# A change to a kernel

A Trainium2 kernel in raw Bass. Each change is traced through the code before it is run; then its result is given, and at the end why.

## The inputs

From the reference program:

~~~python
kernel_name = 'mk_adj_resnorm_d1_adj_256_44df92'
_drawn_inputs = setup_inputs
def setup_inputs(seed: int = 0):
    np.random.seed(seed)
    _w = jnp.asarray
    def _rec_inputs():
        import jax
        import jax.numpy as jnp
        _gk = jax.random.key(seed)
        x = -0.0005146 + 1 * jax.random.normal(jax.random.fold_in(_gk, 1), (8, 2048, 256), jnp.float32)
        _w = (1.0 + jnp.arange(2048, dtype=jnp.float32)) ** -0.5
        _w = _w / _w.mean()
        _pij = jnp.clip(0.015625 * _w[:, None] * _w[None, :], 0.0, 1.0)
        _a = jax.random.uniform(jax.random.fold_in(_gk, 2), (8, 2048, 2048)) < _pij
        adj = _a.astype(jnp.int32)
        return x, adj
    x, adj = _rec_inputs()
    def _L0_gnn_setup():
        import jax, jax.numpy as jnp
        import numpy as np
        B, N, C, OUT, S = (4, 2048, 256, 256, 25)
        DENSITY = 0.008
        key = jax.random.key(seed)
        kA, kX, kW = jax.random.split(key, 3)
        A = jax.random.bernoulli(kA, DENSITY, (B, N, N)).astype(jnp.int32)
        X = jax.random.normal(kX, (B, N, C), dtype=jnp.float32)
        W = jax.random.normal(kW, (2 * C, OUT), dtype=jnp.float32) * np.float32(1.0 / np.sqrt(2 * C))
        b = jnp.zeros((OUT,), dtype=jnp.float32)
        return {'A': A, 'X': X, 'W': W, 'b': b}
    _L0_gnn_all = _L0_gnn_setup()
    _L0_gnn_in = {k: v for k, v in _L0_gnn_all.items() if k in ('W', 'b', )}
    del _L0_gnn_all
    return {
        "x": x,
        "adj": adj,
        "L0_gnn_W": _L0_gnn_in["W"],
        "L0_gnn_b": _L0_gnn_in["b"],
    }
def setup_inputs(seed=0):
    import zlib
    import numpy as np
    out = dict(_drawn_inputs(seed))
    spreads = {'L0_gnn_b': (0.0, 0.1)}
    factors = {}
    for name, (base, spread) in spreads.items():
        noise = np.random.default_rng([zlib.crc32(name.encode()), seed]).standard_normal(out[name].shape)
        drawn = base * np.exp(spread * noise) if base else spread * noise
        out[name] = jnp.asarray(drawn.astype(out[name].dtype))
    for name, factor in factors.items():
        out[name] = (out[name] * factor).astype(out[name].dtype)
    return out
~~~

## The kernel

This version passes the check below. Parts that the changes do not touch are left out, as marked.

~~~python
from contextlib import ExitStack
import concourse.bass as bass
from concourse import mybir
P = 128
S = 25
PLAN = (
    (12, 4, 3),
    (12, 3, 3, 2, 1, 1, 1, 1),
    (9, 4, 2, 2, 2, 1, 1, 1, 1, 1),
    (8, 4, 2, 2, 1, 1, 1, 1, 1, 1, 1, 1),
    (7, 3, 3, 2, 2, 1, 1, 1, 1, 1, 1, 1),
    (6, 3, 3, 2, 2, 2, 1, 1, 1, 1, 1, 1),
    (7, 3, 2, 2, 2, 2, 1, 1, 1, 1, 1, 1),
    (6, 3, 2, 2, 2, 2, 2, 1, 1, 1, 1, 1),
    (6, 3, 2, 2, 2, 2, 2, 1, 1, 1, 1, 1),
    (6, 3, 2, 2, 2, 2, 2, 1, 1, 1, 1, 1),
    (6, 3, 2, 2, 2, 2, 2, 1, 1, 1, 1, 1),
    (6, 3, 2, 2, 2, 2, 1, 1, 1, 1, 1, 1),
    (5, 3, 2, 2, 2, 2, 2, 1, 1, 1, 1, 1),
    (6, 2, 2, 2, 2, 2, 1, 1, 1, 1, 1, 1),
    (5, 3, 2, 2, 2, 2, 1, 1, 1, 1, 1, 1),
    (5, 2, 2, 2, 2, 2, 1, 1, 1, 1, 1, 1),
)
FAR = 13
MORE = S - FAR
KEPT = 16
UNDER_WAY = 4
WORD = 8
ROUND = 8
MEMBER = 128.0
PARTS = 3
LEAD = 6
PAD = 16
BANK = 512
BASE = 8
LIMITS = 65
HEADS = 3
HEADS_AT = (5, 8, 11, 14)
EPS = 1e-5
BIG = 3.4028234663852886e38
ALU = mybir.AluOpType
ACT = mybir.ActivationFunctionType
AX = mybir.AxisListType
BF16 = mybir.dt.bfloat16
F16 = mybir.dt.float16
F32 = mybir.dt.float32
I32 = mybir.dt.int32
def build(nc, x, x_near, x_both, adj_turned, w, bias, out):
    B, N, C = out.shape
    OUT = w.shape[1]
    TILES = B * N // P
    PG = N // P
    CHUNKS = N // P
    NW = N // WORD
    WPC = P // WORD
    CT = C // P
    KT = w.shape[0] // P
    NEAR = [sum(p) for p in PLAN]
    ROUNDS = [-(-n // ROUND) for n in NEAR]
    ROUND_SUM = sum(ROUNDS)
    ROUND_AT = [sum(ROUNDS[:t]) for t in range(PG)]
    HOTS = max(NEAR)
    NR = max(ROUNDS)
    CH = max(len(p) for p in PLAN)
    CELLS = [[(c, r) for r in range(max(p)) for c in range(len(p)) if p[c] > r] for p in PLAN]
    KINDS = sorted(set(PLAN), reverse=True)
    CELL_RUNS = [(k, sum(min(b, r) for b in p), r, sum(1 for b in p if b > r))
                 for k, p in enumerate(KINDS) for r in range(p[0])]
    FIRST = 2 * BANK // P
    assert len(PLAN) == PG == CHUNKS and CT == 2 and KT == 2 * CT and PG % 8 == 0 and B % 2 == 0 and B >= 4
    assert all(list(p) == sorted(p, reverse=True) for p in PLAN)
    assert FAR < KEPT == 2 * WORD and x_near.shape[2] == CH and HOTS <= P // 4
    assert CH + 2 < PG - 1 and 2 <= min(ROUNDS) and NR <= 3 and FIRST < CH <= FIRST + BANK // P
    x_rows = x.rearrange("b n c -> (b n) c")
    out_tiles = out.rearrange("b (t p) c -> (b t) p c", p=P)
    with ExitStack() as ctx:
        def sb(name, shape, dt):
            return ctx.enter_context(nc.sbuf_tensor(name, shape, dt))
        def ps(name, shape, dt):
            return ctx.enter_context(nc.psum_tensor(name, shape, dt))
        def sem(name):
            return ctx.enter_context(nc.semaphore(name))
# ... lines 83 to 96 left out
        steps = sb("steps", [2 * CHUNKS + 2, CHUNKS], BF16)
        cell_of = sb("cell_of", [LIMITS, len(KINDS), HOTS], BF16)
        ones_col = sb("ones_col", [P, 1], F32)
        ones_b = sb("ones_b", [P, P], BF16)
# ... lines 101 to 105 left out
        w_sb = sb("w_sb", [P, KT, OUT], F32)
        b_row = sb("b_row", [1, OUT], F32)
        b_parts = sb("b_parts", [1, PARTS, OUT], BF16)
        b_stack = sb("b_stack", [PARTS, OUT], BF16)
        adj_sb = sb("adj_sb", [P, 2, N], I32)
        xx_sb = sb("xx_sb", [P, 2, 2 * C], F32)
# ... lines 112 to 119 left out
        low = sb("low", [P, 8], F32)
        val = sb("val", [P, 4, CH * P], F16)
        far = sb("far", [P, 2, CH * P], BF16)
        hot = sb("hot", [P, 2, HOTS * P], BF16)
        got = sb("got", [P, 2, FAR + NR, C], F32)
        got_more = sb("got_more", [P, MORE, C], F32)
        more_max = sb("more_max", [P, C], F32)
        index = sb("index", [P, 4, FAR], I32)
        index_more = sb("index_more", [P, MORE], I32)
        flag = sb("flag", [1, 4], I32)
# ... lines 130 to 139 left out
        result = sb("result", [P, 2, OUT], F32)
        heads = sb("heads", [P, CH, C], F32)
        parts = sb("parts", [P, 2 * CH * PARTS, C], BF16)
        numbered = sb("numbered", [P, NW], F32)
        key = sb("key", [P, 4, NW], F32)
# ... lines 145 to 167 left out
        cells_ready = sem("cells_ready")
        weights_in = sem("weights_in")
        bias_split = sem("bias_split")
        bias_in = sem("bias_in")
        adj_in = [sem(f"adj_in{i}") for i in range(2)]
        x_in = [sem(f"x_in{i}") for i in range(2)]
# ... lines 174 to 177 left out
        heads_begun = sem("heads_begun")
        heads_in = sem("heads_in")
        sign_ready = sem("sign_ready")
        mask_ready = sem("mask_ready")
# ... lines 182 to 193 left out
        far_ready = sem("far_ready")
        bits_ready = sem("bits_ready")
        numbered_ready = sem("numbered_ready")
        key_ready = sem("key_ready")
        first_ready = sem("first_ready")
        over_ready = sem("over_ready")
        index_ready = sem("index_ready")
        flag_ready = sem("flag_ready")
        flag_at_vec = sem("flag_at_vec")
        flag_by_vec = sem("flag_by_vec")
        flag_at_pool = sem("flag_at_pool")
        flag_by_pool = sem("flag_by_pool")
        rows_at_vec = sem("rows_at_vec")
        far_begun = sem("far_begun")
        more_ready = sem("more_ready")
        more_gathered = sem("more_gathered")
        more_done = sem("more_done")
        landed = [sem(f"landed{place}") for place in range(UNDER_WAY)]
        near_ready = sem("near_ready")
        near_used = sem("near_used")
        agg_ready = sem("agg_ready")
        at_ready = sem("at_ready")
        at_moved = sem("at_moved")
        layer_ready = sem("layer_ready")
        y_ready = sem("y_ready")
        mean_ready = sem("mean_ready")
        spread_ready = sem("spread_ready")
        std_ready = sem("std_ready")
        rstd_ready = sem("rstd_ready")
        shift_ready = sem("shift_ready")
        result_ready = sem("result_ready")
        stored = [sem(f"stored{i}") for i in range(2)]
        hi_ready = sem("hi_ready")
        rest_of_hi = sem("rest_of_hi")
        mid_ready = sem("mid_ready")
        rest_of_mid = sem("rest_of_mid")
        lo_ready = sem("lo_ready")
        vec = sem("vec")
        CONST_FILLS = 19 + WORD
        CONST_POOL = CONST_FILLS + 6 + WORD
        def done(T):
            return T + (BASE + 1)
        def rounds_done(g, t, k):
            return g * ROUND_SUM + (ROUND_AT[t] + k + 1 + BASE)
        def chunks_done(g, c):
            return g * CH + (c + 1 + BASE)
        class Tile:
            def __init__(self, pair, u, ahead):
                turn, self.t = divmod(u + ahead, PG)
                self.g = 2 * pair + turn
                self.side = turn % 2
                self.i = self.t % 2
                self.q = self.t % 4
                self.T = 2 * PG * pair + (u + ahead)
                self.before = PG * pair + (u + ahead) // 2
                self.fixed = isinstance(pair, int)
                self.there = not self.fixed or 0 <= self.T < TILES
        def each_step(engine, step):
            for u in range(-LEAD, 1):
                step(0, u)
            with engine.Fori(0, B // 2 - 1) as pair:
                for u in range(1, 2 * PG + 1):
                    step(pair, u)
            for u in range(1, 2 * PG + 1):
                step(B // 2 - 1, u)
        def landed_of(a, n):
            k = a.t * FAR + n
            place = k % UNDER_WAY
            of_graph = len(range(place, PG * FAR, UNDER_WAY))
            return landed[place], (16 * of_graph) * a.g + 16 * (k // UNDER_WAY + 1)
        block = ctx.enter_context(nc.Block())
        @block.sync
        def _(sp):
            def load_adj(a):
                sp.dma_start(adj_sb[:, a.i, :], adj_turned[a.T]).then_inc(adj_in[a.i], 16)
            def load_heads(g, n):
                at = slice(n * HEADS, (n + 1) * HEADS)
                sp.dma_start(heads[:, at, :], x_near[g, :, at, :]).then_inc(heads_in, 16)
            def load_x(a):
                sp.dma_start(xx_sb[:, a.i, :], x_both[a.T]).then_inc(x_in[a.i], 16)
            def step(pair, u):
                a = Tile(pair, u, 2)
                if a.there:
                    b = Tile(pair, u, 0)
                    sp.wait_ge(vacant_ready, done(a.T))
                    sp.sem_inc(vacant_begun, 1)
                    if b.there:
                        sp.wait_ge(near_used, rounds_done(b.g, b.t, ROUNDS[b.t] - 1))
                    sp.dma_start(hot[P - 1:P, a.i, 0:NEAR[a.t] * P].rearrange("o (s n) -> o s n", n=P),
                                 vacant[0:NEAR[a.t], a.q, :]).then_inc(vacant_in[a.i], 16)
                a = Tile(pair, u, LEAD + 2)
                if a.there:
                    sp.wait_ge(sign_ready, done(a.T - 2))
                    sp.sem_inc(adj_begun, 1)
                    load_adj(a)
                a = Tile(pair, u, 1)
                if a.there and not (a.fixed and a.T < 2):
                    sp.wait_ge(y_ready, done(a.T - 2))
                    sp.sem_inc(x_begun, 1)
                    load_x(a)
                a = Tile(pair, u, -1)
                if a.there:
                    sp.wait_ge(result_ready, done(a.T))
                    sp.sem_inc(store_begun, 1)
                    sp.dma_start(out_tiles[a.T], result[:, a.i, :]).then_inc(stored[a.i], 16)
                a = Tile(pair, u, 0)
                if a.t in HEADS_AT and a.there and not (a.fixed and a.g + 2 >= B):
                    n = HEADS_AT.index(a.t)
                    sp.wait_ge(lo_ready, chunks_done(a.g + 1, (n + 1) * HEADS - 1))
                    sp.sem_inc(heads_begun, 1)
                    load_heads(a.g + 2, n)
            for i in range(2):
                sp.sem_inc(stored[i], 16)
            for T in range(2):
                load_adj(Tile(0, T, 0))
            for n in range(CH // HEADS):
                load_heads(0, n)
            for T in range(2):
                load_x(Tile(0, T, 0))
            sp.dma_start(b_row[:], bias.rearrange("(a o) -> a o", a=1)).then_inc(weights_in, 16)
            sp.dma_start(w_sb[:], w.rearrange("(k p) o -> p k o", p=P)).then_inc(weights_in, 16)
            sp.wait_ge(bias_split, 5)
            for n in range(PARTS):
                sp.dma_start(b_stack[n:n + 1, :], b_parts[:, n, :]).then_inc(bias_in, 16)
            sp.wait_ge(lo_ready, chunks_done(0, CH - 1))
            for n in range(CH // HEADS):
                load_heads(1, n)
            each_step(sp, step)
            for i in range(2):
                sp.wait_ge(stored[i], 16 + 16 * (TILES // 2))
        @block.gpsimd
        def _(pool):
            pool.memset(ident_f[:], 0.0).then_inc(const_pool, 1)
            pool.memset(pack_tmp[:], 0.0).then_inc(const_pool, 1)
            pool.memset(ones_col[:], 1.0).then_inc(const_pool, 1)
            pool.memset(eps_col[:], EPS).then_inc(const_pool, 1)
            pool.memset(rank_col[:], 1.0 - MEMBER).then_inc(const_pool, 1)
            pool.memset(full_col[:], -(S + 0.5)).then_inc(const_pool, 1)
            pool.memset(half_col[:], -BIG / 2).then_inc(const_pool, 1)
            pool.memset(all_col[:], float(S)).then_inc(const_pool, 1)
            pool.memset(one_b[:], 1.0).then_inc(const_pool, 1)
            pool.memset(ones_b[:], 1.0).then_inc(const_pool, 1)
            pool.memset(local_b[:], 1.0).then_inc(const_pool, 1)
            pool.memset(last_b[:], 0.0).then_inc(const_pool, 1)
            pool.memset(later_b[:, 0:2 * CHUNKS], 0.0).then_inc(const_pool, 1)
# ... lines 339 to 376 left out
            pool.affine_select(out=steps[:], in_=steps[:], compare_op=ALU.not_equal, fill=1.0, base=0,
                               pattern=[[-2, CHUNKS]], channel_multiplier=1).then_inc(cells_ready, 1)
            pool.wait_ge(cells_ready, 5)
            pool.affine_select(out=steps[:], in_=steps[:], compare_op=ALU.not_equal, fill=-1.0, base=-1,
                               pattern=[[-2, CHUNKS]], channel_multiplier=1).then_inc(cells_ready, 1)
            for k, s, r, n in CELL_RUNS:
                pool.memset(cell_of[LIMITS - 1:LIMITS, k, s:s + n], -float(r)).then_inc(cells_ready, 1)
            def gather(to, at, landed):
                pool.indirect_dma_start(
                    out=to, out_offset=None, in_=x_rows,
                    in_offset=bass.IndirectOffsetOnAxis(ap=at, axis=0)).then_inc(landed, 16)
            def step(pair, u):
                a = Tile(pair, u, 0)
                pool.wait_ge(index_ready, done(a.T))
                pool.wait_ge(agg_ready, done(a.T - 2))
                pool.sem_inc(far_begun, 1)
                for s in range(FAR):
                    if u > 0 or s >= UNDER_WAY:
                        pool.wait_ge(*landed_of(a, s - UNDER_WAY))
                        pool.sem_inc(far_begun, 1)
                    gather(got[:, a.i, s, :], index[:, a.q, s:s + 1], landed_of(a, s)[0])
                pool.wait_ge(flag_ready, done(a.T))
                pool.sem_inc(flag_at_pool, 1)
                overflow = pool.value_load(flag[0:1, a.q:a.q + 1])
                pool.sem_inc(flag_by_pool, 1)
                with pool.If(overflow != 0):
                    pool.wait_ge(more_ready, 1)
                    for s in range(MORE):
                        gather(got_more[:, s, :], index_more[:, s:s + 1], more_gathered)
                    pool.drain()
                    pool.sem_clear(more_ready)
                pool.sem_inc(more_done, 1)
                if u == 2 * PG - 1:
                    for s in range(FAR - UNDER_WAY, FAR):
                        pool.wait_ge(*landed_of(a, s))
                        pool.sem_inc(far_begun, 1)
            for count in (flag_by_pool, more_done):
                pool.sem_inc(count, BASE)
            with pool.Fori(0, B // 2) as pair:
                for u in range(2 * PG):
                    step(pair, u)
        @block.scalar
        def _(act):
            def read_flag(a):
                act.wait_ge(flag_by_vec, done(a.T - 4))
                act.wait_ge(flag_by_pool, done(a.T - 4))
                act.activation(flag[:, a.q:a.q + 1], flag_ps, ACT.Copy).then_inc(flag_ready, 1)
            def read_degree(a):
                act.activation(above[:, a.i:a.i + 1], degree_ps, ACT.Sign, bias=full_col[:]).then_inc(above_ready, 1)
            def read_rest(a):
                act.wait_ge(agg_ready, done(a.T - 4))
                act.activation(rest[:, a.q:a.q + 1], vacant_ps, ACT.Copy).then_inc(rest_ready, 1)
            def read_cells(a):
                act.activation(unfilled[:], cells_ps, ACT.Relu, bias=ones_col[0:HOTS, :],
                               scale=-1.0).then_inc(unfilled_ready, 1)
            def read_counts(a):
                act.activation(counts[:, a.i, :], counts_ps, ACT.Copy).then_inc(counts_ready, 1)
            def make_limits(a):
                act.wait_ge(counts_ready, done(a.T))
                act.activation(limit[0:2 * CHUNKS + 2, :], counts[:, a.i, :], ACT.Relu, bias=all_col[:],
                               scale=-1.0).then_inc(limit_ready, 1)
            def make_low(a):
                k = a.t % 8
                act.wait_ge(above_ready, done(a.T))
                act.activation(low[:, k:k + 1], above[:, a.i:a.i + 1], ACT.Identity, bias=half_col[:],
                               scale=-BIG / 2).then_inc(low_ready, 1)
            def make_vacant(a):
                act.wait_ge(unfilled_ready, done(a.T))
                act.activation(vacant[:, a.q, :], unfilled[:], ACT.Sign).then_inc(vacant_ready, 1)
            def move_ranks(a, half):
                first, last = ((0, FIRST), (FIRST, CH))[half]
                act.wait_ge(ranks_in_ps, 2 * a.T + (half + 1 + BASE))
                act.wait_ge(hot_ready, done(a.T - 4))
                act.activation(val[:, a.q, first * P:last * P], z_ps[:, 0:(last - first) * P], ACT.Relu,
                               bias=rank_col[:]).then_inc(val_ready, 1)
            def take_sign(a):
                act.wait_ge(adj_in[a.i], 16 * a.before + 16)
                act.activation(sign[:], adj_sb[:, a.i, :], ACT.Sign).then_inc(sign_ready, 1)
            def make_mask(a):
                act.wait_ge(sign_ready, done(a.T))
                act.activation(mask_t[:, a.q, :], sign[:], ACT.Square).then_inc(mask_ready, 1)
            def move_numbered(a):
                act.wait_ge(bits_ready, done(a.T))
                act.activation(numbered[:], bits_ps[:, 1, :], ACT.Copy).then_inc(numbered_ready, 1)
            def move_agg(a):
                act.wait_ge(at_ready, done(a.T))
                act.activation(agg_t[:, a.i, :], at_ps, ACT.Copy).then_inc(at_moved, 1)
            def deviate(a):
                at = slice(a.i, a.i + 1)
                act.wait_ge(y_ready, done(a.T))
                act.activation(minus_mean[:, at], total[:, at], ACT.Copy, scale=-1.0 / OUT).then_inc(mean_ready, 1)
                act.wait_ge(mean_ready, done(a.T))
                act.activation(squares[:], y[:, a.i, :], ACT.Square, bias=minus_mean[:, at],
                               accum_out=spread[:, at]).then_inc(spread_ready, 1)
                act.wait_ge(spread_ready, done(a.T))
                act.activation(std[:, at], spread[:, at], ACT.Sqrt, bias=eps_col[:],
                               scale=1.0 / OUT).then_inc(std_ready, 1)
            def finish(a):
                at = slice(a.i, a.i + 1)
                act.wait_ge(rstd_ready, done(a.T))
                act.activation(shift[:, at], minus_mean[:, at], ACT.Copy, scale=rstd[:, at]).then_inc(shift_ready, 1)
                act.wait_ge(stored[a.i], 16 * a.before + 16)
                act.wait_ge(shift_ready, done(a.T))
                act.activation(result[:, a.i, :], y[:, a.i, :], ACT.Identity, bias=shift[:, at],
                               scale=rstd[:, at]).then_inc(result_ready, 1)
            def part(side, c, n, k=1):
                at = (side * PARTS + n) * CH + c
                return parts[:, at:at + k, :]
            def make_hi(g, side, c, k=1):
                act.wait_ge(heads_in, (16 * (CH // HEADS)) * g + 16 * ((c + k - 1) // HEADS + 1))
                if c == 0 and k == 1:
                    act.wait_ge(near_ready, rounds_done(g - 1, 0, -1))
                act.activation(part(side, c, 0, k), heads[:, c:c + k, :], ACT.Copy).then_inc(hi_ready, k)
            def make_mid(g, side, c, k=1):
                act.wait_ge(rest_of_hi, chunks_done(g, c + k - 1))
                act.activation(part(side, c, 1, k), heads[:, c:c + k, :], ACT.Copy).then_inc(mid_ready, k)
            def make_lo(g, side, c, k=1):
                act.wait_ge(rest_of_mid, chunks_done(g, c + k - 1))
                act.activation(part(side, c, 2, k), heads[:, c:c + k, :], ACT.Copy).then_inc(lo_ready, k)
            def step(pair, u):
                a0, a2, a3, a4, a5 = (Tile(pair, u, k) for k in (0, 2, 3, 4, 5))
                last, next = Tile(pair, u, -1), Tile(pair, u, LEAD)
                if a2.there or a5.there:
                    act.wait_ge(small_in_ps, done(a5.T))
                if a2.there:
                    read_flag(a2)
                if a4.there:
                    read_degree(a4)
                if a3.there:
                    read_rest(a3)
                if a4.there:
                    read_cells(a4)
                if a5.there:
                    read_counts(a5)
                    make_limits(a5)
                if a4.there:
                    make_low(a4)
                    make_vacant(a4)
                if last.there:
                    deviate(last)
                if a5.there:
                    move_ranks(a5, 0)
                if next.there:
                    take_sign(next)
                if a5.there:
                    move_ranks(a5, 1)
                if a3.there:
                    move_numbered(a3)
                if a0.there:
                    move_agg(a0)
                if last.there:
                    finish(last)
                if next.there:
                    make_mask(next)
                if a0.there and not (a0.fixed and a0.g + 1 >= B):
                    g, side, t = a0.g + 1, 1 - a0.side, a0.t
                    if t < CH:
                        make_hi(g, side, t)
                    if 1 <= t < CH + 1:
                        make_mid(g, side, t - 1)
                    if 2 <= t < CH + 2:
                        make_lo(g, side, t - 2)
            for count in (sign_ready, mask_ready, counts_ready, limit_ready, flag_ready, above_ready, low_ready,
                          rest_ready, unfilled_ready, vacant_ready, val_ready, numbered_ready, at_moved, mean_ready,
                          spread_ready, std_ready, shift_ready, result_ready, hi_ready, mid_ready, lo_ready):
                act.sem_inc(count, BASE)
            act.wait_ge(const_pool, CONST_POOL + 1)
            act.wait_ge(cells_ready, 4)
            act.wait_ge(weights_in, 32)
            act.activation(b_parts[:, 0, :], b_row[:], ACT.Copy).then_inc(bias_split, 1)
            act.wait_ge(bias_split, 2)
            act.activation(b_parts[:, 1, :], b_row[:], ACT.Copy).then_inc(bias_split, 1)
            act.wait_ge(bias_split, 4)
            act.activation(b_parts[:, 2, :], b_row[:], ACT.Copy).then_inc(bias_split, 1)
            make_hi(0, 0, 0, CH)
            make_mid(0, 0, 0, CH)
            make_lo(0, 0, 0, CH)
            each_step(act, step)
        @block.tensor
        def _(pe):
            def sum_over(a):
                pe.wait_ge(over_ready, done(a.T))
                return pe.matmul(flag_ps, ones_col[:], top[:, a.q, FAR:FAR + 1], start=True, stop=True,
                                 skip_group_check=True)
            def sum_vacant(a):
                pe.wait_ge(vacant_ready, done(a.T))
                return pe.matmul(vacant_ps, vacant[0:NEAR[a.t], a.q, :], ones_b[0:NEAR[a.t], 0:1], start=True,
                                 stop=True, skip_group_check=True)
            def place_limits(a):
                pe.wait_ge(limit_ready, done(a.T))
                pe.matmul(cells_ps, cell_of[:, KINDS.index(PLAN[a.t]), :], limit[:], start=True, stop=True,
                          skip_group_check=True)
                return pe.matmul(degree_ps, counts[:, a.i, :], last_b[:], start=True, stop=True,
                                 skip_group_check=True)
            def count(a):
                pe.wait_ge(mask_ready, done(a.T))
                for c in range(CHUNKS):
                    mm = pe.matmul(counts_ps, later_b[:, 2 * (CHUNKS - 1 - c):2 * (2 * CHUNKS - c)],
                                   mask_t[:, a.q, c * P:(c + 1) * P], start=(c == 0), stop=(c == CHUNKS - 1),
                                   skip_group_check=True)
                return mm
            def rank(a, half):
                first, last = ((0, FIRST), (FIRST, CH))[half]
                pe.wait_ge(val_ready, 2 * a.T + (half + BASE))
                for c in range(first, last, BANK // P):
                    n = min(BANK // P, last - c) * P
                    to = (c - first) * P
                    mm = pe.matmul(z_ps[:, to:to + n], local_b[:], mask_t[:, a.q, c * P:c * P + n], start=True,
                                   stop=True, skip_group_check=True)
                mm.then_inc(ranks_in_ps, 1)
            def words(a):
                near_chunks = len(PLAN[a.t])
                pe.wait_ge(far_ready, done(a.T))
                pe.wait_ge(key_ready, done(a.T - 1))
                pe.matmul(bits_ps[:, 1, :], one_b[:], word_rank[:], start=True, stop=False, skip_group_check=True)
                for c in range(CHUNKS):
                    of = far[:, a.i, c * P:(c + 1) * P] if c < near_chunks else mask_t[:, a.q, c * P:(c + 1) * P]
                    mm = pe.matmul(bits_ps[:, :, c * WPC:(c + 1) * WPC], of,
                                   pack[:, None, :].to_broadcast([P, 2, WPC]), start=False, stop=(c == CHUNKS - 1),
                                   skip_group_check=True)
                mm.then_inc(bits_ready, 1)
            def near(a, k):
                if k >= ROUNDS[a.t]:
                    return
                if k == 0:
                    pe.wait_ge(hot_ready, done(a.T))
                    pe.wait_ge(vacant_in[a.i], 16 * a.before + 16)
                    pe.wait_ge(lo_ready, chunks_done(a.g, CH - 1))
                pe.wait_ge(near_used, rounds_done(a.g, a.t, k - 1))
                for s in range(k * ROUND, min((k + 1) * ROUND, NEAR[a.t])):
                    c = CELLS[a.t][s][0]
                    for n in range(PARTS):
                        mm = pe.matmul(near_ps[:, s - k * ROUND:s - k * ROUND + 1, :],
                                       hot[:, a.i, s * P:(s + 1) * P],
                                       parts[:, (a.side * PARTS + n) * CH + c, None, :],
                                       start=(n == 0), stop=(n == PARTS - 1), skip_group_check=True)
                mm.then_inc(near_ready, 1)
            def turn_agg(a):
                for c in range(CT):
                    mm = pe.transpose(at_ps[:, c * P:(c + 1) * P], agg[:, a.i, c * P:(c + 1) * P], ident_f[:])
                mm.then_inc(at_ready, 1)
            def layer(a):
                pe.wait_ge(at_moved, done(a.T))
                pe.wait_ge(x_in[a.i], 16 * a.before + 16)
                pe.matmul(layer_ps, ones_b[0:PARTS, :], b_stack[:], start=True, stop=False, skip_group_check=True)
                for k in range(KT):
                    of = xx_sb[:, a.i, C + k * P:C + (k + 1) * P] if k < CT else \
                        agg_t[:, a.i, (k - CT) * P:(k - CT + 1) * P]
                    mm = pe.matmul(layer_ps, of, w_sb[:, k, :], start=False, stop=(k == KT - 1),
                                   skip_group_check=True)
                mm.then_inc(layer_ready, 1)
            def step(pair, u):
                a0, a1, a2, a3, a4, a5 = (Tile(pair, u, k) for k in range(6))
                last = Tile(pair, u, -1)
                if a2.there or a5.there:
                    if last.there:
                        pe.wait_ge(y_ready, done(last.T))
                    if a4.there:
                        pe.wait_ge(counts_ready, done(a4.T))
                    if a2.there:
                        mm = sum_over(a2)
                    if a3.there:
                        mm = sum_vacant(a3)
                    if a4.there:
                        mm = place_limits(a4)
                    if a5.there:
                        mm = count(a5)
                    mm.then_inc(small_in_ps, 1)
                if a5.there:
                    rank(a5, 0)
                if a1.there:
                    near(a1, 1)
                if a5.there:
                    rank(a5, 1)
                if a3.there:
                    words(a3)
                if a0.there:
                    if a5.there:
                        pe.wait_ge(counts_ready, done(a5.T))
                    elif a4.there:
                        pe.wait_ge(unfilled_ready, done(a4.T))
                    elif a3.there:
                        pe.wait_ge(rest_ready, done(a3.T))
                    elif a2.there:
                        pe.wait_ge(flag_ready, done(a2.T))
                    if last.there:
                        pe.wait_ge(y_ready, done(last.T))
                    pe.wait_ge(agg_ready, done(a0.T))
                    turn_agg(a0)
                    layer(a0)
                if a1.there:
                    near(a1, 2)
                if a2.there:
                    near(a2, 0)
            for count_of in (small_in_ps, ranks_in_ps, bits_ready, near_ready, at_ready, layer_ready):
                pe.sem_inc(count_of, BASE)
            pe.wait_ge(const_pool, CONST_POOL + 1)
            pe.wait_ge(const_vec, 2)
            pe.wait_ge(weights_in, 32)
            pe.wait_ge(bias_in, 16 * PARTS)
            pe.wait_ge(cells_ready, 6 + 2 * len(CELL_RUNS))
            each_step(pe, step)
        @block.vector
        def _(dve):
            marks = [0]
            def mark(ins):
                ins.then_inc(vec, 1)
                marks[0] += 1
                return marks[0]
            def after(m):
                dve.wait_ge(vec, m)
            def restart():
                after(marks[0])
                dve.sem_clear(vec)
                marks[0] = 0
            def mark_far(a):
                p = PLAN[a.t]
                dve.wait_ge(val_ready, 2 * a.T + (2 + BASE))
                c = 0
                while c < len(p):
                    e = c
                    while e < len(p) and p[e] == p[c]:
                        e += 1
                    rest_of = dve.tensor_scalar(far[:, a.i, c * P:e * P], val[:, a.q, c * P:e * P],
                                                near_of[:, p[c]:p[c] + 1], None, ALU.is_gt)
                    c = e
                rest_of.then_inc(far_ready, 1)
            def mark_cells(a):
                p = PLAN[a.t]
                s = 0
                for r in range(p[0]):
                    n = sum(1 for b in p if b > r)
                    one_hot = dve.tensor_scalar(hot[0:P - 1, a.i, s * P:(s + n) * P], val[0:P - 1, a.q, 0:n * P], r + 1.0,
                                                None, ALU.is_equal)
                    s += n
                one_hot.then_inc(hot_ready, 1)
            def reduce_near(a, k):
                if k >= ROUNDS[a.t]:
                    return
                n = min(ROUND, NEAR[a.t] - k * ROUND)
                dve.wait_ge(near_ready, rounds_done(a.g, a.t, k))
                dve.tensor_reduce(got[:, a.i, FAR + k, :], near_ps[:, 0:n, :].rearrange("p q c -> p c q"), AX.X,
                                  ALU.max).then_inc(near_used, 1)
            def words_of(n):
                m = mark(dve.tensor_copy(word_int[:, 0:n], word_top[:, 0:n]))
                dve.tensor_tensor(score[:, 0:n, :], word_top[:, 0:n, None].to_broadcast([P, n, WORD]),
                                  behind[:, 0:n, :], ALU.add)
                after(m)
                m = mark(dve.tensor_tensor(bits_on[:, 0:n, :], word_int[:, 0:n, None].to_broadcast([P, n, WORD]),
                                           bit_of[:, 0:n, :], ALU.bitwise_and))
                after(m)
                return mark(dve.scalar_tensor_tensor(
                    cand[:, 0:n * WORD], bits_on[:, 0:n, :].rearrange("p a b -> p (a b)"), 0.0,
                    score[:, 0:n, :].rearrange("p a b -> p (a b)"), ALU.is_gt, ALU.mult))
            def within(to, of, j, a):
                at = NEAR[a.t] + j
                return dve.scalar_tensor_tensor(to, places[:, at:at + of.shape[1]], rest[:, a.q:a.q + 1], of,
                                                ALU.is_lt, ALU.mult)
            def row_of(to, at, a):
                return dve.tensor_scalar(to, at, -1.0 / 256, row_base[:, bass.ds(a.g, 1)], ALU.mult, ALU.add)
            def find(a, inner, middle):
                def between():
                    if inner:
                        inner.pop(0)()
# ... lines 741 to 766 left out
                dve.wait_ge(over_ready, done(a.T))
                row_of(index[:, a.q, :], top[:, a.q, 0:FAR], a).then_inc(index_ready, 1)
            def find_more(a):
                m = mark(dve.max(word_top[:, 0:8], key[:, a.q, :]))
                after(m)
                m = mark(dve.match_replace(key_left[:], word_top[:, 0:8], key[:, a.q, :], 0.0))
                for r in range(8, 2 * KEPT, 8):
                    after(m)
                    m = mark(dve.max(word_top[:, r:r + 8], key_left[:]))
                    after(m)
                    if r + 8 < 2 * KEPT:
                        m = mark(dve.match_replace(key_left[:], word_top[:, r:r + 8], key_left[:], 0.0))
                m = words_of(2 * KEPT)
                for r in range(0, 2 * KEPT, 8):
                    after(m)
                    m = mark(dve.max(first_more[:, r:r + 8], cand[:]))
                    after(m)
                    if r + 8 < 2 * KEPT:
                        m = mark(dve.match_replace(cand[:], first_more[:, r:r + 8], cand[:], 0.0))
                m = mark(within(top_more[:], first_more[:, FAR:S], FAR, a))
                after(m)
                row_of(index_more[:], top_more[:], a).then_inc(more_ready, 1)
            def wait_rows(a):
                dve.wait_ge(near_used, rounds_done(a.g, a.t, ROUNDS[a.t] - 1))
                for s in range(FAR - UNDER_WAY, FAR):
                    dve.wait_ge(*landed_of(a, s))
            def combine(a):
                rows = FAR + ROUNDS[a.t]
                k = a.t % 8
                dve.wait_ge(flag_ready, done(a.T))
                dve.sem_inc(flag_at_vec, 1)
                overflow = dve.value_load(flag[0:1, a.q:a.q + 1])
                dve.sem_inc(flag_by_vec, 1)
                before = marks[0]
                with dve.If(overflow != 0):
                    find_more(a)
                    dve.wait_ge(more_done, done(a.T))
                    m = mark(dve.tensor_reduce(more_max[:], got_more[:].rearrange("p q c -> p c q"), AX.X, ALU.max))
                    after(m)
                    wait_rows(a)
                    m = mark(dve.tensor_tensor(got[:, a.i, 0, :], got[:, a.i, 0, :], more_max[:], ALU.max))
                    after(m)
                    dve.sem_clear(vec)
                    if before:
                        dve.sem_inc(vec, before)
                marks[0] = before
                wait_rows(a)
                dve.sem_inc(rows_at_vec, 1)
                m = marks[0]
                while rows > 2:
                    half = rows // 2
                    if m != before:
                        after(m)
                    m = mark(dve.tensor_tensor(got[:, a.i, 0:half, :], got[:, a.i, 0:half, :],
                                               got[:, a.i, rows - half:rows, :], ALU.max))
                    rows -= half
                after(m)
                dve.wait_ge(low_ready, done(a.T))
                dve.scalar_tensor_tensor(agg[:, a.i, :], got[:, a.i, 0, :], low[:, k:k + 1], got[:, a.i, 1, :],
                                         ALU.max, ALU.max).then_inc(agg_ready, 1)
            def residual(a):
                dve.wait_ge(layer_ready, done(a.T))
                dve.scalar_tensor_tensor(y[:, a.i, :], layer_ps, 0.0, xx_sb[:, a.i, 0:C], ALU.max, ALU.add,
                                         accum_out=total[:, a.i:a.i + 1]).then_inc(y_ready, 1)
            def invert(a):
                dve.wait_ge(std_ready, done(a.T))
                dve.reciprocal(rstd[:, a.i:a.i + 1], std[:, a.i:a.i + 1]).then_inc(rstd_ready, 1)
            def take_hi(g, side, c, k=1):
                at = side * PARTS * CH + c
                dve.wait_ge(hi_ready, chunks_done(g, c + k - 1))
                dve.tensor_tensor(heads[:, c:c + k, :], heads[:, c:c + k, :], parts[:, at:at + k, :],
                                  ALU.subtract).then_inc(rest_of_hi, k)
            def take_mid(g, side, c, k=1):
                at = (side * PARTS + 1) * CH + c
                dve.wait_ge(mid_ready, chunks_done(g, c + k - 1))
                dve.tensor_tensor(heads[:, c:c + k, :], heads[:, c:c + k, :], parts[:, at:at + k, :],
                                  ALU.subtract).then_inc(rest_of_mid, k)
            def step(pair, u):
                a0, a1, a2, a3, a4 = (Tile(pair, u, k) for k in range(5))
                last = Tile(pair, u, -1)
                inner = []
                if a0.there and not (a0.fixed and a0.g + 1 >= B):
                    g, side, t = a0.g + 1, 1 - a0.side, a0.t
                    if 1 <= t < CH + 1:
                        inner.append(lambda: take_hi(g, side, t - 1))
                    if 2 <= t < CH + 2:
                        inner.append(lambda: take_mid(g, side, t - 2))
                def third():
                    if a1.there:
                        reduce_near(a1, 2)
                if last.there:
                    residual(last)
                if a1.there:
                    reduce_near(a1, 0)
                if a0.there:
                    combine(a0)
                if last.there:
                    invert(last)
                if a1.there:
                    reduce_near(a1, 1)
                if a2.there:
                    mark_cells(a2)
                if a4.there:
                    mark_far(a4)
                if a3.there:
                    find(a3, inner, third)
                else:
                    third()
                    for take in inner:
                        take()
                if a0.t % 4 == 0:
                    restart()
            for count in (hot_ready, far_ready, key_ready, over_ready, index_ready, flag_by_vec, near_used, agg_ready,
                          y_ready, rstd_ready, rest_of_hi, rest_of_mid):
                dve.sem_inc(count, BASE)
            dve.wait_ge(const_pool, CONST_POOL + 1)
            dve.tensor_reduce(pack_f[:], pack_tmp[:], AX.X, ALU.add).then_inc(const_vec, 1)
            dve.wait_ge(const_vec, 1)
            dve.tensor_copy(pack[:], pack_f[:]).then_inc(const_vec, 1)
            dve.wait_ge(bias_split, 1)
            dve.tensor_tensor(b_row[:], b_row[:], b_parts[:, 0, :], ALU.subtract).then_inc(bias_split, 1)
            dve.wait_ge(bias_split, 3)
            dve.tensor_tensor(b_row[:], b_row[:], b_parts[:, 1, :], ALU.subtract).then_inc(bias_split, 1)
            take_hi(0, 0, 0, CH)
            take_mid(0, 0, 0, CH)
            dve.wait_ge(cells_ready, 6)
            for k, s, _, n in CELL_RUNS:
                dve.tensor_copy(cell_of[0:2 * CHUNKS + 2, k, s:s + n], steps[:, 0:n]).then_inc(cells_ready, 1)
            each_step(dve, step)
def kernel(**inputs):
    import numpy as np
    import concourse.bacc as bacc
    from concourse.bass_utils import run_bass_kernel_spmd
    x, adj = (np.ascontiguousarray(inputs[name]) for name in ("x", "adj"))
    B, N, C = x.shape
    T, H = N // P, C // P
    padded = np.full((B, N + PAD, C), -BIG, x.dtype)
    padded[:, :N, :] = x
    near = max(len(p) for p in PLAN)
    heads = x[:, :near * P, :].reshape(B, near, P, C).transpose(0, 2, 1, 3).copy()
    heads[:, P - 1] = -2.0 ** 120
    turned = x.reshape(B, T, P, H, P).transpose(0, 1, 4, 3, 2).reshape(B * T, P, C)
    laid = {
        "x": padded,
        "x_near": heads,
        "x_both": np.ascontiguousarray(np.concatenate([x.reshape(B * T, P, C), turned], axis=2)),
        "adj_turned": np.ascontiguousarray(
            adj.reshape(B, T, P, T, P).transpose(0, 1, 4, 3, 2).reshape(B * T, P, N)),
        "L0_gnn_W": np.ascontiguousarray(inputs["L0_gnn_W"]),
        "L0_gnn_b": np.ascontiguousarray(inputs["L0_gnn_b"]),
    }
    nc = bacc.Bacc("TRN2", target_bir_lowering=False, num_devices=1)
    arrays, args = {}, []
    for name, a in laid.items():
        arrays[f"in_{name}"] = a
        args.append(nc.dram_tensor(f"in_{name}", a.shape, mybir.dt.from_np(a.dtype), kind="ExternalInput").ap())
    out = nc.dram_tensor("out", x.shape, F32, kind="ExternalOutput").ap()
    build(nc, *args, out)
    return run_bass_kernel_spmd(nc, [arrays], core_ids=[0]).results[0]["out"]
~~~

## The check

Each version is built for the chip and then run in the instruction-level simulator with its race detector on. The run must end, and the outputs must be finite and agree with the reference within bounds. A version can fail by a data race, a semaphore race, a deadlock, NaN or inf, wrong values, a read of memory that it has not written, or a refusal by the build. The simulator fills memory that was never written with NaN and refuses most reads of bytes that still belong to an earlier tile. The race detector takes semaphore waits and drains, with what follows from them, as order. Queue order serves between TensorE's matmuls and transposes, except in the row-tile case below; on another engine it does not order a compute instruction's write after an earlier compute instruction's read, whatever the distance. It also counts as data races, when nothing orders them, two engines on one PSUM bank and 32-partition quadrant, reads included; two matmuls from different row tiles of one tiling mode into one bank and quadrant; and two Pool instructions in which different Q7 cores both read or both write the same 16 partitions, the cores being counted from each operand's start partition. A wait on an engine's compute instruction covers its earlier compute instructions. Most reads of SBUF or PSUM bytes last written under another tensor's name are refused, padding included.

## Change 1, to the kernel above

~~~diff
--- before.py
+++ after.py
@@ -24,7 +24,6 @@
 FAR = 13
 MORE = S - FAR
 KEPT = 16
-UNDER_WAY = 4
 WORD = 8
 ROUND = 8
 MEMBER = 128.0
@@ -208,7 +207,7 @@
         more_ready = sem("more_ready")
         more_gathered = sem("more_gathered")
         more_done = sem("more_done")
-        landed = [sem(f"landed{place}") for place in range(UNDER_WAY)]
+        gathered = [sem(f"gathered{i}") for i in range(2)]
         near_ready = sem("near_ready")
         near_used = sem("near_used")
         agg_ready = sem("agg_ready")
@@ -248,19 +247,16 @@
                 self.before = PG * pair + (u + ahead) // 2
                 self.fixed = isinstance(pair, int)
                 self.there = not self.fixed or 0 <= self.T < TILES
-        def each_step(engine, step):
+        def each_step(engine, step, at_start, start):
             for u in range(-LEAD, 1):
+                if u == at_start:
+                    start()
                 step(0, u)
             with engine.Fori(0, B // 2 - 1) as pair:
                 for u in range(1, 2 * PG + 1):
                     step(pair, u)
             for u in range(1, 2 * PG + 1):
                 step(B // 2 - 1, u)
-        def landed_of(a, n):
-            k = a.t * FAR + n
-            place = k % UNDER_WAY
-            of_graph = len(range(place, PG * FAR, UNDER_WAY))
-            return landed[place], (16 * of_graph) * a.g + 16 * (k // UNDER_WAY + 1)
         block = ctx.enter_context(nc.Block())
         @block.sync
         def _(sp):
@@ -312,13 +308,14 @@
                 load_x(Tile(0, T, 0))
             sp.dma_start(b_row[:], bias.rearrange("(a o) -> a o", a=1)).then_inc(weights_in, 16)
             sp.dma_start(w_sb[:], w.rearrange("(k p) o -> p k o", p=P)).then_inc(weights_in, 16)
-            sp.wait_ge(bias_split, 5)
-            for n in range(PARTS):
-                sp.dma_start(b_stack[n:n + 1, :], b_parts[:, n, :]).then_inc(bias_in, 16)
-            sp.wait_ge(lo_ready, chunks_done(0, CH - 1))
-            for n in range(CH // HEADS):
-                load_heads(1, n)
-            each_step(sp, step)
+            def start():
+                sp.wait_ge(bias_split, 5)
+                for n in range(PARTS):
+                    sp.dma_start(b_stack[n:n + 1, :], b_parts[:, n, :]).then_inc(bias_in, 16)
+                sp.wait_ge(lo_ready, chunks_done(0, CH - 1))
+                for n in range(CH // HEADS):
+                    load_heads(1, n)
+            each_step(sp, step, -1, start)
             for i in range(2):
                 sp.wait_ge(stored[i], 16 + 16 * (TILES // 2))
         @block.gpsimd
@@ -391,10 +388,7 @@
                 pool.wait_ge(agg_ready, done(a.T - 2))
                 pool.sem_inc(far_begun, 1)
                 for s in range(FAR):
-                    if u > 0 or s >= UNDER_WAY:
-                        pool.wait_ge(*landed_of(a, s - UNDER_WAY))
-                        pool.sem_inc(far_begun, 1)
-                    gather(got[:, a.i, s, :], index[:, a.q, s:s + 1], landed_of(a, s)[0])
+                    gather(got[:, a.i, s, :], index[:, a.q, s:s + 1], gathered[a.i])
                 pool.wait_ge(flag_ready, done(a.T))
                 pool.sem_inc(flag_at_pool, 1)
                 overflow = pool.value_load(flag[0:1, a.q:a.q + 1])
@@ -406,10 +400,6 @@
                     pool.drain()
                     pool.sem_clear(more_ready)
                 pool.sem_inc(more_done, 1)
-                if u == 2 * PG - 1:
-                    for s in range(FAR - UNDER_WAY, FAR):
-                        pool.wait_ge(*landed_of(a, s))
-                        pool.sem_inc(far_begun, 1)
             for count in (flag_by_pool, more_done):
                 pool.sem_inc(count, BASE)
             with pool.Fori(0, B // 2) as pair:
@@ -542,16 +532,17 @@
                 act.sem_inc(count, BASE)
             act.wait_ge(const_pool, CONST_POOL + 1)
             act.wait_ge(cells_ready, 4)
-            act.wait_ge(weights_in, 32)
-            act.activation(b_parts[:, 0, :], b_row[:], ACT.Copy).then_inc(bias_split, 1)
-            act.wait_ge(bias_split, 2)
-            act.activation(b_parts[:, 1, :], b_row[:], ACT.Copy).then_inc(bias_split, 1)
-            act.wait_ge(bias_split, 4)
-            act.activation(b_parts[:, 2, :], b_row[:], ACT.Copy).then_inc(bias_split, 1)
-            make_hi(0, 0, 0, CH)
-            make_mid(0, 0, 0, CH)
-            make_lo(0, 0, 0, CH)
-            each_step(act, step)
+            def start():
+                act.wait_ge(weights_in, 32)
+                act.activation(b_parts[:, 0, :], b_row[:], ACT.Copy).then_inc(bias_split, 1)
+                act.wait_ge(bias_split, 2)
+                act.activation(b_parts[:, 1, :], b_row[:], ACT.Copy).then_inc(bias_split, 1)
+                act.wait_ge(bias_split, 4)
+                act.activation(b_parts[:, 2, :], b_row[:], ACT.Copy).then_inc(bias_split, 1)
+                make_hi(0, 0, 0, CH)
+                make_mid(0, 0, 0, CH)
+                make_lo(0, 0, 0, CH)
+            each_step(act, step, -2, start)
         @block.tensor
         def _(pe):
             def sum_over(a):
@@ -672,10 +663,11 @@
                 pe.sem_inc(count_of, BASE)
             pe.wait_ge(const_pool, CONST_POOL + 1)
             pe.wait_ge(const_vec, 2)
-            pe.wait_ge(weights_in, 32)
-            pe.wait_ge(bias_in, 16 * PARTS)
             pe.wait_ge(cells_ready, 6 + 2 * len(CELL_RUNS))
-            each_step(pe, step)
+            def start():
+                pe.wait_ge(weights_in, 32)
+                pe.wait_ge(bias_in, 16 * PARTS)
+            each_step(pe, step, 0, start)
         @block.vector
         def _(dve):
             marks = [0]
@@ -788,8 +780,7 @@
                 row_of(index_more[:], top_more[:], a).then_inc(more_ready, 1)
             def wait_rows(a):
                 dve.wait_ge(near_used, rounds_done(a.g, a.t, ROUNDS[a.t] - 1))
-                for s in range(FAR - UNDER_WAY, FAR):
-                    dve.wait_ge(*landed_of(a, s))
+                dve.wait_ge(gathered[a.i], (16 * FAR) * a.before + 16 * FAR)
             def combine(a):
                 rows = FAR + ROUNDS[a.t]
                 k = a.t % 8
@@ -883,16 +874,17 @@
             dve.tensor_reduce(pack_f[:], pack_tmp[:], AX.X, ALU.add).then_inc(const_vec, 1)
             dve.wait_ge(const_vec, 1)
             dve.tensor_copy(pack[:], pack_f[:]).then_inc(const_vec, 1)
-            dve.wait_ge(bias_split, 1)
-            dve.tensor_tensor(b_row[:], b_row[:], b_parts[:, 0, :], ALU.subtract).then_inc(bias_split, 1)
-            dve.wait_ge(bias_split, 3)
-            dve.tensor_tensor(b_row[:], b_row[:], b_parts[:, 1, :], ALU.subtract).then_inc(bias_split, 1)
-            take_hi(0, 0, 0, CH)
-            take_mid(0, 0, 0, CH)
             dve.wait_ge(cells_ready, 6)
             for k, s, _, n in CELL_RUNS:
                 dve.tensor_copy(cell_of[0:2 * CHUNKS + 2, k, s:s + n], steps[:, 0:n]).then_inc(cells_ready, 1)
-            each_step(dve, step)
+            def start():
+                dve.wait_ge(bias_split, 1)
+                dve.tensor_tensor(b_row[:], b_row[:], b_parts[:, 0, :], ALU.subtract).then_inc(bias_split, 1)
+                dve.wait_ge(bias_split, 3)
+                dve.tensor_tensor(b_row[:], b_row[:], b_parts[:, 1, :], ALU.subtract).then_inc(bias_split, 1)
+                take_hi(0, 0, 0, CH)
+                take_mid(0, 0, 0, CH)
+            each_step(dve, step, -2, start)
 def kernel(**inputs):
     import numpy as np
     import concourse.bacc as bacc
~~~

### Trace

**Step 1. Hunks in order.**
- `UNDER_WAY` is removed.
- The four `landed` semaphores become two, `gathered[i]`.
- `each_step` takes `at_start, start` and calls `start()` before one prologue step. `landed_of` goes.
- SP: the `b_stack` loads and `load_heads(1, n)` move to just before u=-1.
- Pool: the 13 gathers into `got[:, a.i, s, :]` lose their throttle and increment `gathered[a.i]`. The wait at `u == 2 * PG - 1` goes.
- ACT: the bias split and the first `make_hi/mid/lo` move to before u=-2.
- PE: waits on `weights_in` and `bias_in` move to before u=0.
- DVE: `wait_rows` waits on `gathered`. The `cell_of` copies come earlier, and the bias and head subtractions move to before u=-2.

**Step 2. Gather counts.** B*N/P gives TILES = 128. `before = PG*pair + (u+ahead)//2` equals T//2 for tile T.
- T=0 waits `gathered[0]` >= 208, and T=1 waits `gathered[1]` >= 208.
- T=2 waits 208*1+208 = 416.
- T=64 waits 208*32+208 = 6864 on side 0.
- T=127 waits 208*63+208 = 13312 on side 1, the total of 64 tiles of 13 gathers.

Each semaphore starts at 0 and receives no BASE, and the formula has none. The counts agree.

**Step 3. Can increments from another tile meet the wait?** The Trainium skill's DMA page warns that two DMAs sharing a semaphore make a partial count meaningless. Here the wait needs every increment of the tile. Could gathers of T+2 contribute early? Pool first executes `pool.wait_ge(agg_ready, done(a.T - 2))`. For T=2 that is 9, and `agg_ready` is 8 plus one per finished combine, so it means tile 0's combine is done. That combine ran `wait_rows`, hence saw 208. Tile 2's first increment therefore follows tile 0's full count. The same holds across the back edge: T=32 waits for the combine of 30. No ambiguous value is waited for.

**Step 4. Buffers of the gathers.**
- `got[:, i, s]` for s=0..12 are disjoint destinations. Reuse by T+2 is behind `agg_ready` of T, whose instruction follows the combine's reads through `after(m)` waits.
- `index[:, a.q]` has four slots. DVE at step u writes tile u+3, the slot of tile u-1. `combine(u-1)` on the same queue had already waited for all 13 gathers of u-1, so their index reads are over. The slot is free.
- Near maxima go to `FAR + k`, which gathers do not touch.

**Step 5. What the removed Pool waits covered.** They ordered a gather after the one four places earlier on the same semaphore, and at the loop end they covered the skipped case u=0, s<4. With full-count waits neither is needed. `far_begun` receives fewer increments; no printed line waits on it. The overflow path keeps `more_ready`, `pool.drain()` and `more_done`. Its `got_more` order never came from `landed`: DVE waits for `more_done`, then reduces. A later overflow waits for a fresh `more_ready`, raised after the earlier combine.

**Step 6. Is the Pool queue overfilled?** The Trainium skill's hang page names too many descriptors for the 16 KiB per partition carveout. Thirteen gathers of 128 rows at 16 bytes are about 26 KB of descriptors per side. The rings occupy 16 partitions each, up to 256 KiB a ring. Even two tiles plus the 12 extra gathers, 38 in total, are about 78 KB. The count stays clear of the bound.

**Step 7. Bias chain.** ACT makes `bias_split` 1 and waits 2. DVE waits 1 and makes 2. ACT makes 3, DVE waits 3 and makes 4, ACT waits 4 and makes 5. SP waits 5 before u=-1. Both partners call start at u=-2. `b_row` and `w_sb` loads are issued by SP before its loop, so `weights_in` 32 arrives. DVE reads `b_row` only behind ACT's increment, which follows `weights_in`.

**Step 8. Do ACT and DVE reach u=-2?** Steps -6 to -3 must not need `start`.
- ACT at -3 takes the sign of T=3, whose `adj_sb` load SP issues at its step -5. It uses `small_in_ps` from PE's step -3.
- PE at -3 needs the mask of T=2, made by ACT at -4; `far_ready` of T=0, from DVE at -4; and `vacant_ready` of T=0, from ACT at -4.
- DVE at -3 marks T=1 from `val` moved at ACT's -4, then finds T=0 from bits and numbers of step -3. Part of `find` is left out; the printed portion uses no head or bias data.

None uses `parts`, `b_stack` or `w_sb`. The first `near`, for T=0, ends PE's step -2.

**Step 9. Is there a cycle at -2?** PE's `near(T=0, 0)` waits `lo_ready` >= chunks_done(0, 11) = 20, that is 8 + 12. ACT's start produces it before ACT's step -2, needing `heads_in` 64 (four loads already issued) and DVE's `take_hi` and `take_mid`. PE's small sums and `rank` precede `near`, so ACT's step -2 is fed. `vacant_in[0]` comes from SP's step -2, which needs only `vacant_ready` of T=0. SP's `sign_ready` for T=4 comes from ACT's step -2. All progress.

**Step 10. SP at -1 and PE at 0.** SP start waits 5 and 20, both reached by ACT's start. It issues three `b_stack` loads (`bias_in` 48) and heads of graph 1. Then step -1 loads `vacant_in[1]` for T=1, which PE needs at its -1. PE's start at 0 waits 48 afterwards; its first `layer` is in step 0, so `w_sb` and `b_stack` are covered. Heads of graph 1 overwrite `heads` only after `make_lo`, and ACT's first need for them is the end of step 0, a step later than their issue. Does the wait 64+16 become newly ambiguous? The four loads and that wait keep their order; the change affects only when they are issued.

**Step 11. `cells_ready`.** DVE waits 6 and adds its copies, now without waiting for ACT. ACT's wait for 4 sits below 6, so the copies cannot help meet it. PE still waits for 6 + 2*runs. The copies write partitions 0..33 and Pool's memsets partition 64. They are disjoint.

**Step 12. Transitive order lost.** PE's early steps previously ran behind `bias_in`. Their operands have their own waits, among them `mask_ready`, `limit_ready`, `val_ready`, `lo_ready`, `vacant_in`. `const_pool`, `const_vec` and `cells_ready` stay ahead of the loop. `vec` marks are not used in `start`, so the restart at u=-4 is consistent.

**Step 13. Forecast.** No fault was found. The riskiest new access is the unthrottled gather into `got`, read by the combine. It is closed by `dve.wait_ge(gathered[a.i], (16 * FAR) * a.before + 16 * FAR)` together with Pool's `agg_ready` wait. The remaining doubt is the lines left out of `find` and the intermediate `heads_in` waits under changed timing. The version is expected to pass.

Verdict before the run: it passes the check (chance of passing: 89 in 100).

### Result

The version failed with a semaphore race.

~~~text
SemaphoreRace: Activation (I-4882) waits for semaphore $115 heads_in >= 80, which can be met by SP (I-87) (incremented it to 80) and also by SP (I-90) (incremented it to 128): on hardware the wait may pass after either.
~~~

## Trying a fix

Activation's wait for 80 is `make_hi(1, 1, 0)` in step 0: 64 from graph 0 plus one graph 1 load. SP issues those four loads with no wait between them, so increments of the fourth, which ends at 128, can help reach 80. Before the change they preceded every loop `load_adj`, and Activation had already waited on such later full-width loads. Calling SP's `start` before step -1 puts them behind the T=6 adjacency load, the last that Activation awaits by step 0; T=7 is awaited only in step 1. Step 10 compared order of issue alone. A repair can order each later increment after the counted ones. Waits between the four loads do this directly and leave the new start place. Other heads loads are three steps apart, with adjacency waits between.

~~~diff
--- before.py
+++ after.py
@@ -315,4 +315,6 @@
                 sp.wait_ge(lo_ready, chunks_done(0, CH - 1))
                 for n in range(CH // HEADS):
+                    if n:
+                        sp.wait_ge(heads_in, 16 * (CH // HEADS + n))
                     load_heads(1, n)
             each_step(sp, step, -1, start)
~~~

SP now waits for 80, 96 and 112 before the second, third and fourth load. Each increment that Activation's wait for 80 does not count is ordered after those it counts, and the waits for 96 and 112 are closed alike. The loads need nothing from other engines once `lo_ready` is met, so no cycle arises. The remaining risk is a second fault hidden behind this one, perhaps among the unthrottled gathers or in the overflow path. Chance of passing: 84 in 100.

The patched version passed the check.

The pass confirms that the three SP waits close this race with SP's `start` left before step -1; the patched version was not run on a chip. The patch cures the fault and gives up the overlap of graph 1's four loads. Starting SP before step -2 may also serve; not run. "Other heads loads are three steps apart" is false for graph 0: its four are issued back to back, but Activation waits for all 64.

## Why change 1 failed

The Trainium skill's DMA page gives the rule: a DMA's 16 increments come from engines that finish independently, so while several DMAs share a semaphore, an intermediate value does not say which bytes have landed. An increment that a `wait_ge` does not count is harmless when it is ordered after the wait or after the increments counted, or when the waiter already knows that the counted ones have landed. Before the change the adjacency loads awaited in `take_sign` protected these lines, by the skill's strongly ordered increment.

On a chip `make_hi` could read chunk 0 before it landed, by the skill page; not run.

The trace in hindsight. Step 10 went wrong. It asked whether "the wait 64+16" becomes ambiguous and closed it with "The four loads and that wait keep their order; the change affects only when they are issued." Being needed "a step later" than issued was taken for a guarantee. Step 3 had applied the right rule to `gathered`, whose wait needs a tile's full 208.

Step 12 listed transitive order lost only for PE, and missed ACT's, which `Tile(pair, u, LEAD + 2)` in SP's step and `take_sign(next)` in ACT's step show. The `vacant_in[1]` load that PE awaits comes after the heads loads, but by the skill's rule for k its dimension of 24 gives 12 engines, so it cannot cover all 16. Step 13 named the intermediate `heads_in` waits as a doubt, yet left them unchecked. The patched version settles that doubt with waits between the loads.

To carry over. When DMA issues move past other loads and several of them share a semaphore with an intermediate wait, recheck which later, awaited 16-engine DMA used to prove the earlier ones landed; issue order alone does not make the partial count safe.
